# A change to a kernel

A Trainium2 kernel in raw Bass. Each change is traced through the code before it is run; then its result is given, and at the end why.

## The inputs

From the reference program:

~~~python
kernel_name = 'mk_conv_preact_d4_conv_nchw32_r4_dac04b'
~~~

The reference program's inputs, by name, type and shape:

~~~text
x: float32 [16, 32, 64, 64]
L0_conv_weight: float32 [32, 32, 3, 3]
L0_conv_bias: float32 [32]
L1_conv_weight_ih: float32 [96, 96]
L1_conv_bias_ih: float32 [96]
L1_conv_weight_hh: float32 [96, 32]
L1_conv_bias_hh: float32 [96]
L2_conv_w_real: float32 [32, 32, 16, 16]
L2_conv_w_imag: float32 [32, 32, 16, 16]
L3_conv_kernel_re: float32 [32, 32, 64, 33]
L3_conv_kernel_im: float32 [32, 32, 64, 33]
L3_conv_bias: float32 [32, 1, 1]
~~~

## The kernel

This version passes the check below. Parts that the changes do not touch are left out, as marked.

~~~python
import numpy as np
import concourse.bass as bass
from concourse import mybir
from contextlib import ExitStack
F32 = mybir.dt.float32
ALU = mybir.AluOpType
ACT = mybir.ActivationFunctionType
B, C, H, W = 16, 32, 64, 64
HM = 4
H4 = H // HM
P = HM * C
ROWS = H4 * W
KW = W // 2
NYQ = W // 2 + 1
PADK = NYQ + 1
MODES = 16
GB = 4
NG = B // GB
TILE = 2 * HM * B
XT = 2 * B
CHUNK_T = 16
CHUNK = CHUNK_T * XT
NCHUNK = 2 * H * 4 // CHUNK_T
PLANES = 3 * HM * B
EPS = 1e-5
WARM_X, WARM_CONV_NORM, WARM_SCAN_END, WARM_OPERAND, WARM_SQUARES, WARM_NORM = 6, 8, 8, 16, 8, 16
def constants():
# ... lines 28 to 32 left out
    group = np.kron(np.ones((HM, HM)), np.kron(np.eye(C // 2), np.ones((2, 2)))) / (2 * HM)
    fw = np.zeros((2, W, 2, 2, PADK))
    k = np.arange(NYQ)
    at = np.where(k < KW, 8 * (k // 8) + 2 * (k % 4) + (k // 4) % 2, KW)
    for b in range(2):
        fw[b][:, 0, b, at] = cos[:, :NYQ]
        fw[b][:, 1, b, at] = -sin[:, :NYQ]
    fh = np.stack([np.stack([cos, -sin], 1), np.stack([sin, cos], 1)])
    j = np.arange(H)
    row = 4 * (2 * (j // 8) + j % 2) + (j // 2) % 4
# ... lines 43 to 49 left out
    iw = np.concatenate([np.kron(np.eye(2), back_r), np.kron(np.eye(2), back_i)])
    parts = dict(ident=ident, fw=fw.reshape(P, -1), fh=fh.reshape(P, -1), ih=ih, iw=iw)
    return group.astype(np.float32), {k: v.astype(np.float32) for k, v in parts.items()}
KEPT_COLS = dict(ident=P, ih=P, iw=2 * W)
FORWARD_COLS = dict(fw=4 * PADK, fh=2 * H)
def program(nc, x, conv_w, conv_b, scan_wi, scan_wh, scan_b, w2, w3, w9, out_b, group_d, const_d, out):
    ctx = ExitStack()
    with ctx:
        def sem(name):
            return ctx.enter_context(nc.semaphore(name))
        def sb(name, cols):
            return ctx.enter_context(nc.sbuf_tensor(name, [P, cols], F32))
        image = sb("image", B * ROWS)
        spec = sb("spec", 2 * H * 4 * XT)
        work = sb("work", B * ROWS + 256)
        kept = sb("kept", sum(KEPT_COLS.values()))
# ... lines 66 to 72 left out
        psum = ctx.enter_context(nc.psum_tensor("psum", [P, 8, 512], F32))
        cm = {}
        for buf, widths in ((kept, KEPT_COLS), (forward_m, FORWARD_COLS)):
            at = 0
            for k, n in widths.items():
                cm[k] = buf[:, at:at + n]
                at += n
        at = [0]
        def sm(n):
            at[0] += n
            return small[:, at[0] - n:at[0]]
# ... lines 84 to 99 left out
        bias_s = sm(6)
        PADW = W + 2
        upper = [spec[:, i * H4 * PADW:(i + 1) * H4 * PADW] for i in range(2)]
        lower = [spec[:, (2 + i) * H4 * PADW:(3 + i) * H4 * PADW] for i in range(2)]
        HB = B * H4 // 2
        off = 4 * H4 * PADW
        def scan_buf():
            nonlocal off
            off += HB
            return spec[:, off - HB:off]
        state = [scan_buf() for _ in range(2)]
        upper_e = spec[:, off:off + 4 * HB]
        lower_e = spec[:, off + 4 * HB:off + 8 * HB]
        off += 8 * HB
        def edges_of(h, parity):
            at_ = (2 * parity + h) * HB
            return upper_e[:, at_:at_ + HB], lower_e[:, at_:at_ + HB]
        gr, gz, pre1, pre2, keep, mix = [[scan_buf() for _ in range(2)] for _ in range(6)]
        gn = [psum[:, 4 * h + 2, HB:2 * HB] for h in range(2)]
        bias_z = spec[:, off:off + 4 * C]
        columns = work[:, 0:B * ROWS]
        stage = work[:, 0:4096]
        by_w = work[:, 4096:8192]
        by_h = work[:, 8192:8192 + C * 4 * PADK]
        w2_m = work[:, 12544:16640]
        diag = [work[:, i * CHUNK_T * PLANES:(i + 1) * CHUNK_T * PLANES] for i in range(4)]
        w3_m = [w2_m[:, 1024 * i:1024 + 1024 * i] for i in range(4)]
        spec9 = conv_m[:, 0:16 * XT]
        squares = [diag[3][:, CHUNK * (i + 1):CHUNK * (i + 2)] for i in range(4)] \
            + [scan_m[:, CHUNK * (i % 2):CHUNK * (i % 2) + CHUNK] for i in range(4)]
        l2_copy = diag[3][:, 0:CHUNK]
        nyq = matrices[:, 0:2 * H * B]
        t_sum = psum[:, 6, :]
        t_pool = matrices[:, 2 * H * B:2 * H * B + H * B // 2]
        ystage = work[:, 0:4096]
        by_kh = work[:, 4096:8192]
        by_kw = work[:, 8192:12288]
        x_first = [sem(f"x_first{u}") for u in range(GB)]
        x_in = [None] + [sem(f"x_in{j}") for j in range(1, NG)]
        conv_w_in, scan_w_in, group_in, const_in = map(sem, ("conv_w_in", "scan_w_in", "group_in", "const_in"))
        conv_b_in, small_in = sem("conv_b_in"), sem("small_in")
        w2_in = sem("w2_in")
        w3_in = [sem(f"w3_in{i}") for i in range(4)]
        conv_zeroed, scan_zeroed, pads_zeroed, eps_set = map(sem, ("conv_zeroed", "scan_zeroed", "pads_zeroed", "eps_set"))
        table_in = sem("table_in")
        half0, half1 = sem("half0"), sem("half1")
        carried = sem("carried")
        stat0, stat1 = sem("stat0"), sem("stat1")
        sum0, sum1 = sem("sum0"), sem("sum1")
        dev0, dev1 = sem("dev0"), sem("dev1")
        norm_act, norm_pool = sem("norm_act"), sem("norm_pool")
        conv_done, conv_added = sem("conv_done"), sem("conv_added")
        columns_ready, last_columns = sem("columns_ready"), sem("last_columns")
        bias_spread, bias_turned, bias_written = map(sem, ("bias_spread", "bias_turned", "bias_written"))
        cur_first = [sem(f"cur_first{h}") for h in range(2)]
        cur_in = [sem(f"cur_in{parity}") for parity in range(2)]
        state_ready = [sem(f"state_ready{h}") for h in range(2)]
        sedge_ready = [sem(f"sedge_ready{h}") for h in range(2)]
        h_sum = [sem(f"h_sum{h}") for h in range(2)]
        lower_ready = [sem(f"lower_ready{h}") for h in range(2)]
        r_sum, z_sum, n_sum = [[sem(f"{g}_sum{h}") for h in range(2)] for g in "rzn"]
        r_gate, z_gate, n_gate = [[sem(f"{g}_gate{h}") for h in range(2)] for g in "rzn"]
        reset_done = [sem(f"reset_done{h}") for h in range(2)]
        pre_ready = [sem(f"pre_ready{h}") for h in range(2)]
        keep_ready = [sem(f"keep_ready{h}") for h in range(2)]
        mix_ready = [sem(f"mix_ready{h}") for h in range(2)]
        added = [sem(f"added{h}") for h in range(2)]
        staged = [sem(f"staged{q}") for q in range(2)]
        t_done, t_act, t_dve = sem("t_done"), sem("t_act"), sem("t_dve")
        w_done, w_act, w_dve = sem("w_done"), sem("w_act"), sem("w_dve")
        h_done, h_act, h_dve = sem("h_done"), sem("h_act"), sem("h_dve")
        half2 = sem("half2")
        stat2, sum2, dev2 = sem("stat2"), sem("sum2"), sem("dev2")
        stat3, sum3, dev3 = sem("stat3"), sem("sum3"), sem("dev3")
        diag_zeroed = sem("diag_zeroed")
        l2_pos, l2_pool, l2_neg = sem("l2_pos"), sem("l2_pool"), sem("l2_neg")
        l2_done, l2_moved = sem("l2_done"), sem("l2_moved")
        l2_added, l2_pool_added = sem("l2_added"), sem("l2_pool_added")
        sq_done, sq_summed = sem("sq_done"), sem("sq_summed")
        pos_ready, pos_pool, neg_ready = sem("pos_ready"), sem("pos_pool"), sem("neg_ready")
        mix_done, y_moved = sem("mix_done"), sem("y_moved")
        nyq_moved, sym, sym_pool = sem("nyq_moved"), sem("sym"), sem("sym_pool")
        ystaged = sem("ystaged")
        a_done, a_act, a_dve = sem("a_done"), sem("a_act"), sem("a_dve")
        b_done, b_act, b_dve = sem("b_done"), sem("b_act"), sem("b_dve")
        c_done, image_done = sem("c_done"), sem("image_done")
        stored = sem("stored")
        def steps_mean(n):
            return 1 + n + 2
        def steps_var(n):
            return steps_mean(n) + 3
        def steps_all(n):
            return steps_var(n) + 2
        KGN = steps_all(GB)
        EXTRA0 = steps_all(1) + steps_all(GB - 1) - KGN
        HALF_ADDED = 4 + 15 - 4
        L2_ADDED = 3 + 2 * HALF_ADDED
        STAT3 = 12
        ENERGY = 8.0 / (H * W) ** 2
        ds = bass.ds
        def images(j, n=GB):
            return image[:, ds(j * (GB * ROWS), n * ROWS)]
        def sc0_ready(j, u):
            return steps_all(1) if j is None and u == 0 else EXTRA0 + KGN * (1 if j is None else j + 1)
        def rows_of(buf, u):
            return buf[u % 2].rearrange("p (h w) -> p h w", w=PADW)[:, :, 1:1 + W]
        def source(j, u):
            return image[:, ds(j * (GB * ROWS) + u * ROWS, ROWS)].rearrange("p (h w) -> p h w", w=W)
        def to_cols(op, j, u, cols, *func, **kw_):
            dst = columns.rearrange("p (w b h) -> p w b h", b=B, h=H4)[:, cols, ds(j * GB + u, 1), :] \
                .rearrange("p w o h -> p (o h) w")
            src = image[:, ds(j * (GB * ROWS) + u * ROWS, ROWS)].rearrange("p (h w) -> p h w", w=W)[:, :, cols]
            return op(dst, src, *func, **kw_)
        def to_stage(copy, j, q, *func, rows_=slice(0, H4)):
            src = images(j)[:, q * 2 * ROWS:(q + 1) * 2 * ROWS].rearrange("p (b h w) -> p b h w", b=2, w=W)
            dst = stage[:, q * 2 * ROWS:(q + 1) * 2 * ROWS].rearrange("p (h b w) -> p b h w", b=2, w=W)
            return copy(dst[:, :, rows_], src[:, :, rows_], *func)
        def by_channel(copy, dst, n, *func):
            to = dst.rearrange("p (c m e) -> p m c e", m=P, e=2)[:, 16 * n:16 * n + 16]
            return copy(to, psum[:, n, :].rearrange("p (m c e) -> p m c e", m=16, e=2), *func)
        def to_by_h(copy, k, q, ri, *func):
            banks, chans = (2, 3) if k < 5 else (1, 2)
            at_ = (2 * k + 4) % 8
            src = psum[H * q:H * q + H, at_:at_ + banks, 0:4 * PADK * chans] \
                .rearrange("p n (c r m e) -> p n c r m e", c=chans, r=2, e=2)[:, :, :, ri]
            dst = by_h[H * ri:H * ri + H, :].rearrange("p (q m c e) -> p q m c e", q=2, c=C, e=2) \
                [:, q, :, 6 * k:6 * k + banks * chans].rearrange("p m (n c) e -> p n c m e", n=banks)
            return copy(dst, src, *func)
        def to_spectrum(copy, j, n, *func):
            if n < 8:
                g, t = n // 4, n % 4
                src = psum[:, n, :].rearrange("p (b r k) -> p b r k", b=GB, r=2)
                dst = spec[:, :].rearrange("p (g k t r b) -> p g t b r k", g=2, k=H, t=4, r=2)
                dst = dst[:, g, t, ds(j * GB, GB)]
            else:
                src = psum[:, 0, 0:2 * 16 * GB].rearrange("p (b r k) -> p b r k", b=GB, r=2)
                dst = spec9.rearrange("p (k r b) -> p b r k", k=16, r=2)[:, ds(j * GB, GB)]
            return copy(dst, src, *func)
        rstd_bank = psum[:, 5, 256:256 + B]
        def positive(multiply, slot, m, columns_, dev):
            src = columns_[C * m:C * m + C, :].rearrange("p (t r b) -> p t r b", r=2, b=B)
            dst = diag[slot][C * m:C * m + C, :].rearrange("p (t k q b) -> p t k q b", k=3, q=4, b=B)[:, :, 1:3, m, :]
            scale = dev[C * m:C * m + C, :].unsqueeze(1).unsqueeze(1).broadcast_to([C, CHUNK_T, 2, B])
            return multiply(dst, src, scale, ALU.mult)
        def negated(multiply, slot, m, columns_, dev):
            src = columns_[C * m:C * m + C, :].rearrange("p (t r b) -> p t r b", r=2, b=B)[:, :, 1]
            dst = diag[slot][C * m:C * m + C, :].rearrange("p (t k q b) -> p t k q b", k=3, q=4, b=B)[:, :, 0, m, :]
            scale = dev[C * m:C * m + C, :].unsqueeze(1).broadcast_to([C, CHUNK_T, B])
            return multiply(dst, src, scale, ALU.mult)
        def negative(activation, slot, m):
            d = diag[slot][C * m:C * m + C, :].rearrange("p (t k q b) -> p t k q b", k=3, q=HM, b=B)
            return activation(d[:, :, 0, m, :], d[:, :, 2, m, :], ACT.Copy, scale=-1.0)
        def chunk(c):
            return spec[:, ds(c * CHUNK, CHUNK)]
        def low_result(t, m, half):
            return psum[C * t:C * t + C, 2 * half:2 * half + 2, :] \
                .rearrange("p n (k r q b) -> p (n k) r q b", k=4, r=2, q=4)[:, :, :, m, :]
        def low_copy(m, half):
            return l2_copy[C * m:C * m + C, half * CHUNK // 2:(half + 1) * CHUNK // 2] \
                .rearrange("p (k r b) -> p k r b", r=2, b=B)
        def add_low(add, t, m, half):
            res = low_copy(m, half) if t == 3 else low_result(t, m, half)
            low = spec[C * m:C * m + C, 2 * half * CHUNK:2 * (half + 1) * CHUNK] \
                .rearrange("p (k t r b) -> p k t r b", t=4, r=2, b=B)[:, :, t]
            return add(low, low, res, ALU.add)
        ON_POOL = [(3, m) for m in range(HM)]
        def symmetrise_step(add, ri, half_b, t_buf, k):
            part = slice(half_b * (B // 2), (half_b + 1) * (B // 2))
            y0 = spec[0:C, 0:H * 4 * XT].rearrange("p (k r q b) -> p k r q b", r=2, q=4, b=B)[:, :, ri, 0, part]
            n32 = nyq[0:C, :].rearrange("p (r k b) -> p r k b", r=2, b=B)[:, 1 - ri, :, part]
            ts = t_buf[0:C, :].rearrange("p (k b) -> p k b", b=B // 2)
            back_ = slice(H - 1, 0, -1)
            mirror = ALU.add if ri == 0 else ALU.subtract
            if k == 0:
                return add(ts[:, 1:H], y0[:, 1:H], y0[:, back_], mirror)
            if k == 1:
                return add(ts[:, 0:1], y0[:, 0:1], y0[:, 0:1], mirror)
            if k == 2:
                return add(ts, ts, n32, ALU.subtract if ri == 0 else ALU.add)
            if k == 3:
                return add(y0[:, 1:H], ts[:, 1:H], n32[:, back_], ALU.add)
            return add(y0[:, 0:1], ts[:, 0:1], n32[:, 0:1], ALU.add)
        BY_ACT, BY_DVE = (0, 1, 3, 4, 6, 7), (2, 5)
        T_ORDER = (4, 6, 0, 2, 5, 7, 1, 3)
        def to_kw(copy, k, x_, ri, *func):
            src = psum[H * x_:H * x_ + H, 2 * k:2 * k + 2, :].rearrange("p n (o r h e) -> p (n o) r h e", o=4, r=2, e=2)[:, :, ri]
            dst = by_kw[H * ri:H * ri + H, :].rearrange("p (x h o e) -> p x o h e", x=2, o=C, e=2)[:, x_, 8 * k:8 * k + 8]
            return copy(dst, src, *func)
        block = ctx.enter_context(nc.Block())
        @block.sync
        def _(sp):
            for u in range(GB):
                sp.dma_start(image[:, u * ROWS:(u + 1) * ROWS], x[:, u * ROWS:(u + 1) * ROWS]).then_inc(x_first[u], 16)
            sp.wait_ge(conv_w_in, 16 * 6)
            for j in range(1, NG):
                sp.dma_start(images(j), x[:, j * GB * ROWS:(j + 1) * GB * ROWS]).then_inc(x_in[j], 16)
            sp.wait_ge(scan_zeroed, 1)
            sv = scan_m[:, :].rearrange("p (k m) -> p k m", m=P)
            for hi in range(HM):
                lo, up = max(0, hi - 1), min(HM, hi + 2)
                sp.dma_start(sv[C * hi:C * hi + C, 0:3, C * lo:C * up],
                             scan_wi[:, :, C * (lo - hi + 1):C * (up - hi + 1)]).then_inc(scan_w_in, 16)
                sp.dma_start(sv[C * hi:C * hi + C, 3:5, C * hi:C * hi + C], scan_wh[:, 0:2]).then_inc(scan_w_in, 16)
                sp.dma_start(sv[C * hi:C * hi + C, 6, C * hi:C * hi + C], scan_wh[:, 2]).then_inc(scan_w_in, 16)
# ... lines 304 to 307 left out
            SIDES = ((upper_e, slice(0, P // 2)), (lower_e, slice(P // 2, P)))
            def first_current(h):
                for e, q in SIDES:
                    sp.dma_start(e[q, 2 * HB + h * HB:2 * HB + (h + 1) * HB],
                                 columns[q, 2 * HB + h * HB:2 * HB + (h + 1) * HB]).then_inc(cur_first[h], 16)
            def current(w, parity):
                for e, q in SIDES:
                    sp.dma_start(e[q, parity * 2 * HB:(parity + 1) * 2 * HB],
                                 columns[q, ds(w * (2 * HB), 2 * HB)]).then_inc(cur_in[parity], 16)
            sp.wait_ge(pads_zeroed, 12)
            sp.wait_ge(columns_ready, B // 2)
# ... lines 319 to 339 left out
            with sp.Fori(1, NCHUNK // 4) as q:
                for i in range(4):
                    sp.wait_ge(mix_done, q * 4 + (i - 2))
                    slot = (i + 1) % 4
                    sp.dma_start(w3_m[slot], w3[:, ds(q * 4096 + i * 1024, 1024)]).then_inc(w3_in[slot], 16)
            with sp.Fori(0, NG - 1) as j:
                sp.wait_ge(image_done, j * 16 + 16)
                sp.dma_start(out[:, ds(j * (GB * ROWS), GB * ROWS)], images(j)).then_inc(stored, 16)
            last = (NG - 1) * GB * ROWS
            for i in range(4):
# ... lines 350 to 354 left out
        def _(pool):
            pool.dma_start(group_m[:, :], group_d).then_inc(group_in, 16)
            for hm in range(HM):
                q = slice(C * hm, C * hm + C)
                pool.dma_start(bias_c[q, :], conv_b).then_inc(conv_b_in, 16)
            for hm in range(HM):
                q = slice(C * hm, C * hm + C)
                pool.dma_start(bias_o[q, :], out_b).then_inc(small_in, 16)
                pool.dma_start(bias_s[q, :], scan_b).then_inc(small_in, 16)
            nc.gpsimd.memset(scan_m[:, :], 0.0).then_inc(scan_zeroed, 1)
            def normalise_parts(j, u, first=False):
# ... lines 366 to 368 left out
                up, lo, x_ = rows_of(upper, u), rows_of(lower, u), source(j, u)
                parts = ((slice(P - C, P), up[P - C:P, 1:H4], x_[P - C:P, 0:H4 - 1]),
                         (slice(C, 2 * C), lo[C:2 * C], x_[C:2 * C]),
                         (slice(0, C), lo[0:C, 0:H4 - 1], x_[0:C, 1:H4]))
                for i, (q, to, of) in enumerate(parts):
                    before = 3 * (j * GB + u) + i
                    if before:
                        pool.wait_ge(norm_pool, before)
                    nc.gpsimd.tensor_scalar(to, of, sc0[j % 2][q, u:u + 1], sh0[j % 2][q, u:u + 1],
                                            ALU.mult, ALU.add).then_inc(norm_pool, 1)
            pool.wait_ge(scan_zeroed, 1)
# ... lines 380 to 385 left out
            def lower_edge(h, parity):
                return edges_of(h, parity)[1].rearrange("p (b h) -> p b h", h=H4)[0:C, :, 0:H4 - 1]
            def below(buf):
                return buf.rearrange("p (b h) -> p b h", h=H4)[0:C, :, 1:H4]
            def add_state(h, w):
                col = image[:, h * (B // 2 * ROWS):(h + 1) * (B // 2 * ROWS)] \
                    .rearrange("p (n w) -> p n w", w=W)[:, :, ds(w, 1)]
                nc.gpsimd.tensor_tensor(col, col, state[h].unsqueeze(2), ALU.add).then_inc(added[h], 1)
            def scan_step(h, w, parity):
                pool.wait_ge(keep_ready[h], w)
                pool.wait_ge(mix_ready[h], w)
                nc.gpsimd.tensor_tensor(lower_edge(h, parity), below(mix[h]), below(keep[h]),
                                        ALU.subtract).then_inc(lower_ready[h], 1)
                pool.wait_ge(state_ready[h], w + 1)
                add_state(h, w)
# ... lines 401 to 467 left out
            with pool.Fori(2, NG) as j:
                pool.wait_ge(a_done, j * 8)
                nc.gpsimd.tensor_copy(ystage.rearrange("p (n b) -> p n b", b=GB),
                                      spec[:, :].rearrange("p (n b) -> p n b", b=B)[:, :, ds(j * GB, GB)]
                                      ).then_inc(ystaged, 1)
        @block.tensor
        def _(pe):
            mm = nc.tensor.matmul
            cv = conv_m[:, :].rearrange("p (k m) -> p k m", m=P)
            sv = scan_m[:, :].rearrange("p (k m) -> p k m", m=P)
            def keep_warm(n, data):
                for _ in range(n):
                    mm(psum[:, 4, 0:P], data, data, start=True, stop=True)
            def sum0_of(lo, n, need):
                pe.wait_ge(stat0, need)
                mm(psum[:, 7, 2 * lo:2 * (lo + n)], group_m[:, :], mv0[:, 2 * lo:2 * (lo + n)],
                   start=True, stop=True).then_inc(sum0, 1)
            def sum1_of(lo, n, need):
                pe.wait_ge(stat1, need)
                mm(psum[:, 6, 2 * lo:2 * (lo + n)], group_m[:, :], mv1[:, 2 * lo:2 * (lo + n)],
                   start=True, stop=True).then_inc(sum1, 1)
            def conv_group(j, first, last):
                for u in range(GB):
# ... lines 491 to 495 left out
                    for half in range(2):
# ... lines 497 to 499 left out
                        for kx in range(3):
                            for i, rows_ in enumerate(both):
                                o = slice(i * (P // 2), (i + 1) * (P // 2))
                                last_mm = mm(psum[o, n % 4, :], cv[:, kx, o], rows_[:, 8 * half:8 * half + 8, kx:kx + W],
                                             start=kx == 0, stop=kx == 2)
                        last_mm.then_inc(conv_done, 1)
# ... lines 506 to 518 left out
            pe.wait_ge(bias_spread, 4)
            for g in range(4):
                for row in (C, 2 * C):
                    last = mm(psum[row:row + C, 5, P * g:P * g + P], bias_z[:, C * g:C * g + C], cm["ident"],
                              start=True, stop=True)
            last.then_inc(bias_turned, 1)
            conv_group(NG - 1, False, True)
            sum1_of(0, GB - 1, (NG - 1) * KGN + steps_mean(GB - 1))
            keep_warm(WARM_CONV_NORM, group_m)
            sum1_of(GB - 1, 1, (NG - 1) * KGN + steps_all(GB - 1) + steps_mean(1))
            keep_warm(WARM_CONV_NORM, group_m)
            HALVES = [slice(i * (P // 2), (i + 1) * (P // 2)) for i in range(2)]
            def from_state(h, w, g):
                if g == 0:
                    pe.wait_ge(state_ready[h], w)
                for o in HALVES:
                    mm(psum[o, 4 * h + g, 0:HB], sv[:, g, o], state[h], start=True, stop=False)
            def from_edges(h, g, parity, starts=False):
                for o, e in zip(HALVES, edges_of(h, parity)):
                    last = mm(psum[o, 4 * h + g, 0:HB], sv[:, 3 + g, o], e, start=starts, stop=True)
                return last
            def half_step(h, w, parity, nth):
                from_state(h, w, 0)
                from_state(h, w, 2)
                if nth is None:
                    pe.wait_ge(cur_first[h], 32)
                else:
                    pe.wait_ge(cur_in[parity], nth * 32)
                pe.wait_ge(sedge_ready[h], w)
                pe.wait_ge(lower_ready[h], w)
                from_edges(h, 0, parity).then_inc(r_sum[h], 1)
                from_edges(h, 3, parity, True).then_inc(h_sum[h], 1)
                from_edges(h, 2, parity).then_inc(n_sum[h], 1)
                from_state(h, w, 1)
                from_edges(h, 1, parity).then_inc(z_sum[h], 1)
            pe.wait_ge(scan_w_in, 16 * 14)
            pe.wait_ge(bias_written, 2)
            pe.wait_ge(conv_added, 2 * B)
            half_step(0, 1, 1, None)
            pe.wait_ge(stat1, (NG - 1) * KGN + steps_all(GB - 1) + steps_all(1))
            half_step(1, 1, 1, None)
            with pe.Fori(0, (W - 4) // 4) as i:
                for k in range(4):
                    for h in range(2):
                        half_step(h, i * 4 + (k + 2), k % 2, i * 2 + (k // 2 + 1))
            for w in (W - 2, W - 1):
                for h in range(2):
                    half_step(h, w, w % 2, w // 2)
            bw = by_w.rearrange("p (c m e) -> p m c e", m=P, e=2)
            bh = by_h.rearrange("p (b k c e) -> p b e k c", b=GB, c=C, e=2)
            sg = stage.rearrange("p (q h b w) -> p q h b w", q=2, b=2, w=W)
            pe.wait_ge(const_in, 32)
            pe.wait_ge(r_gate[1], W - 1)
            keep_warm(WARM_SCAN_END, cm["ident"])
            for h in range(2):
                pe.wait_ge(z_gate[h], W - 1)
                pe.wait_ge(pre_ready[h], W - 1)
            def transposes(j, first=False):
                for n in range(8):
                    if first and n % 2 == 0 and n < 4:
                        pe.wait_ge(staged[0], 1 + n // 2)
                    elif n % 4 == 0:
                        pe.wait_ge(staged[n // 4], j + (2 if n == 0 else 1))
                    if not first and n % 2 == 0:
                        pe.wait_ge(w_act, j * 12 + (n - 6))
                        pe.wait_ge(w_dve, j * 12 + (n - 6))
                    for i in range(4):
                        h4 = 4 * (n % 4) + i
                        last = nc.tensor.transpose(psum[:, n, P * i:P * i + P], sg[:, n // 4, h4, :, :], cm["ident"])
                    last.then_inc(t_done, 1)
            def over_w(j, first):
                pe.wait_ge(t_act, j * 6 + 6)
                pe.wait_ge(t_dve, j * 2 + 2)
                for k in range(6):
                    if not first and k < 3:
                        pe.wait_ge(h_act, j * 6 + (k - 2))
                        if k < 2:
                            pe.wait_ge(h_dve, j * 3 + (k - 1))
                    if k >= 4:
                        pe.wait_ge(w_act, j * 12 + 2 * (k - 3))
                        pe.wait_ge(w_dve, j * 12 + 2 * (k - 3))
                    for c in range(6 * k, min(6 * k + 6, C)):
                        last = mm(psum[:, (c // 3 + 4) % 8, 4 * PADK * (c % 3):4 * PADK * (c % 3) + 4 * PADK],
                                  bw[:, :, c // 2, c % 2], cm["fw"],
                                  start=True, stop=True)
                    last.then_inc(w_done, 1)
            def over_h(j, last_group=False):
                pe.wait_ge(w_act, j * 12 + 12)
                pe.wait_ge(w_dve, j * 12 + 12)
                for n in range(8):
                    if not last_group:
                        if n in BY_DVE:
                            pe.wait_ge(t_dve, j * 2 + (3 + BY_DVE.index(n)))
                        else:
                            pe.wait_ge(t_act, j * 6 + (7 + BY_ACT.index(n)))
                    for b in range(GB):
                        last = mm(psum[:, n, 2 * H * b:2 * H * b + 2 * H], bh[:, b, n % 2, 4 * (n // 2):4 * (n // 2) + 4], cm["fh"],
                                  start=True, stop=True)
                    last.then_inc(h_done, 1)
                if last_group:
                    pe.wait_ge(h_act, j * 6 + 2)
                    pe.wait_ge(stat2, B + 2)
                    mm(psum[:, 1, 0:2 * B], group_m, mv, start=True, stop=True).then_inc(sum2, 1)
                pe.wait_ge(h_act, j * 6 + 1)
                fh = cm["fh"].rearrange("p (r k) -> p r k", r=2)
                for b in range(GB):
                    for q in range(4):
                        last = mm(psum[C * q:C * q + C, 0, 32 * b:32 * b + 32], bh[:, b, 0, KW // 2],
                                  fh[:, :, 16 * q:16 * q + 16], start=True, stop=True)
                last.then_inc(h_done, 1)
            transposes(0, True)
            over_w(0, True)
            transposes(1)
            over_h(0)
            with pe.Fori(1, NG - 1) as j:
                over_w(j, False)
                transposes(j + 1)
                over_h(j)
            over_w(NG - 1, False)
            over_h(NG - 1, True)
            def tiles(weights, planes, bank, done, starts=True):
                wt = weights.rearrange("p (t r o) -> p t r o", r=2, o=C)
                pl = planes.rearrange("p (t m) -> p t m", m=PLANES)
                for k in range(CHUNK_T // 4):
                    for r, from_, to in ((0, 64, 192), (1, 0, 128)):
                        for q in range(4):
                            o = psum[C * q:C * q + C, bank, TILE * k:TILE * k + TILE]
                            t = 4 * k + q
                            last = mm(o, wt[:, t, r, :], pl[:, t, from_:to], start=starts and k == 0 and r == 0,
                                      stop=r == 1, skip_group_check=True)
                last.then_inc(done, 1)
            def sum_squares(s_):
                pe.wait_ge(sq_done, s_ + 2 + s_ // 4)
                mm(psum[:, 6 + s_ // 4, :], group_m, squares[s_], start=s_ % 4 == 0, stop=s_ % 4 == 3
                   ).then_inc(sq_summed, 1)
            pe.wait_ge(h_act, 6 * NG - 1)
            keep_warm(WARM_OPERAND, cm["ident"])
            pe.wait_ge(w2_in, 16)
            for c in range(4):
                pe.wait_ge(l2_pos, 3 * (c + 1))
                pe.wait_ge(l2_pool, 2 * (c + 1))
                pe.wait_ge(l2_neg, 3 * (c + 1))
                tiles(w2_m[:, 1024 * c:1024 * c + 1024], diag[c % 2], c, l2_done)
            for s_ in range(4):
                sum_squares(s_)
            pe.wait_ge(stat3, 1)
            mm(psum[:, 5, 0:B], group_m, delta, start=True, stop=True).then_inc(sum3, 1)
            for s_ in range(4, 8):
                if s_ == 6:
                    keep_warm(WARM_SQUARES, cm["ident"])
                sum_squares(s_)
            keep_warm(WARM_NORM, cm["ident"])
            def mix(s_, slot, bank, weights_in, y_needed, starts=True):
                pe.wait_ge(w3_in[slot], weights_in)
                pe.wait_ge(pos_ready, s_ * 3 + 3)
                pe.wait_ge(pos_pool, s_ * 2 + 2)
                pe.wait_ge(neg_ready, s_ * 3 + 3)
                if y_needed is not None:
                    pe.wait_ge(y_moved, y_needed)
                tiles(w3_m[slot], diag[slot], bank, mix_done, starts)
# ... lines 679 to 688 left out
            def back_transposes(j, first):
                if first:
                    src = spec[:, :].rearrange("p (g k r q b) -> p g k r q b", g=2, k=H, r=2, q=4)
                    pe.wait_ge(nyq_moved, 8)
                    pe.wait_ge(sym, 10)
                    pe.wait_ge(sym_pool, 10)
                else:
                    src = ys
                    pe.wait_ge(ystaged, j + 1)
                for i_, n in enumerate(T_ORDER if first else range(8)):
# ... lines 699 to 704 left out
                    for i in range(4):
                        last = nc.tensor.transpose(psum[:, n, P * i:P * i + P], src[:, g, :, :, i, b], cm["ident"])
                    last.then_inc(a_done, 1)
            def back(j, first, last_group=False):
                pe.wait_ge(a_act, j * 6 + 6)
                pe.wait_ge(a_dve, j * 2 + 2)
                for n in range(8):
                    if not first:
                        pe.wait_ge(image_done, j * 16 + (2 * n - 14))
                    for i in range(4):
                        last = mm(psum[:, n, P * i:P * i + P], kh[:, :, 2 * n + i // 2, i % 2], cm["ih"],
                                  start=True, stop=True)
                    last.then_inc(b_done, 1)
# ... lines 718 to 721 left out
                for n in range(8):
# ... lines 723 to 727 left out
                    for i in range(2):
                        for x_ in range(2):
                            at_ = 256 * i + 128 * x_
                            last = mm(psum[:, n, at_:at_ + 128], kwv[:, x_, n, i], cm["iw"], start=True, stop=True)
                    last.then_inc(c_done, 1)
            back_transposes(0, True)
# ... lines 734 to 738 left out
        def _(act):
            a = nc.scalar.activation
            def deviation(d, v_, lo, n, stat_sem, need, dev_sem):
                act.wait_ge(stat_sem, need)
                a(d[:, lo:lo + n], v_[:, lo:lo + n], ACT.Sqrt, bias=eps_c).then_inc(dev_sem, 1)
            def normalise(j, u, first=False):
                act.wait_ge(stat0, sc0_ready(None if first else j, u))
                if not (first and u < 2):
                    act.wait_ge(conv_done, j * 8 + 2 * (u - 1))
                up, lo, x_ = rows_of(upper, u), rows_of(lower, u), source(j, u)
                for to, of, q in ((up, x_, slice(0, P - C)), (lo, x_, slice(2 * C, P))):
                    a(to[q], of[q], ACT.Identity, scale=sc0[j % 2][q, u:u + 1], bias=sh0[j % 2][q, u:u + 1]).then_inc(norm_act, 1)
            def to_columns(j, images_):
                for u in images_:
                    to_cols(a, j, u, slice(0, W), ACT.Identity, scale=sc1[:, u:u + 1],
                            bias=sh1[:, u:u + 1]).then_inc(columns_ready, 1)
            def conv_group(j, first, last):
# ... lines 756 to 773 left out
            for hi in range(HM):
                lo, up = max(0, hi - 1), min(HM, hi + 2)
                act.dma_start(cv[C * hi:C * hi + C, 0:3, C * lo:C * up],
                              conv_w[:, :, C * (lo - hi + 1):C * (up - hi + 1)]).then_inc(conv_w_in, 16)
# ... lines 778 to 789 left out
            turned = psum[:, 5, 0:4 * P].rearrange("p (k m) -> p k m", m=P)
            for row, o in ((C, slice(P // 2, P)), (2 * C, slice(0, P // 2))):
                a(sv[row:row + C, 3:7, o], turned[row:row + C, :, o], ACT.Copy).then_inc(bias_written, 1)
            conv_group(NG - 1, False, True)
# ... lines 794 to 800 left out
            act.wait_ge(stat1, before + steps_all(1))
            to_cols(a, NG - 1, GB - 1, slice(0, W // 2), ACT.Identity, scale=sc1[:, GB - 1:GB],
                    bias=sh1[:, GB - 1:GB]).then_inc(columns_ready, 1)
            def state_edges(h, w, parity):
                act.wait_ge(state_ready[h], w + 1)
                s = state[h].rearrange("p (b h) -> p b h", h=H4)
                up = edges_of(h, parity)[0].rearrange("p (b h) -> p b h", h=H4)
                a(up[P - C:P, :, 1:H4], s[P - C:P, :, 0:H4 - 1], ACT.Copy).then_inc(sedge_ready[h], 1)
            def reset_gate(h, w):
                act.wait_ge(r_sum[h], w)
                a(gr[h], psum[:, 4 * h, 0:HB], ACT.Sigmoid).then_inc(r_gate[h], 1)
            def update_gate(h, w):
                act.wait_ge(z_sum[h], w)
                a(gz[h], psum[:, 4 * h + 1, 0:HB], ACT.Sigmoid).then_inc(z_gate[h], 1)
            def candidate(h, w):
                act.wait_ge(pre_ready[h], w)
                a(gn[h], pre2[h], ACT.Tanh).then_inc(n_gate[h], 1)
            def scan_step(w, parity):
                reset_gate(0, w)
                state_edges(1, w - 1, parity)
                update_gate(0, w)
                candidate(0, w)
                reset_gate(1, w)
                state_edges(0, w, 1 - parity)
                update_gate(1, w)
                candidate(1, w)
# ... lines 827 to 834 left out
            for i in range(2):
                to_stage(a, 0, 0, ACT.Copy, rows_=slice(8 * i, 8 * i + 8)).then_inc(staged[0], 1)
            act.wait_ge(added[1], W)
            def move_by_w(j):
                for i, n in enumerate(BY_ACT):
                    act.wait_ge(t_done, j * 8 + (n + 1))
                    by_channel(a, by_w, n, ACT.Copy).then_inc(t_act, 1)
            def forward(j, last_group=False):
                for k in range(6):
# ... lines 844 to 862 left out
            def square(s_):
                if s_ >= 6:
                    act.wait_ge(sq_summed, s_ - 1)
                buf = squares[s_]
                a(buf, chunk(s_ % 4), ACT.Square).then_inc(sq_done, 1)
                if s_ % 4 == 0:
                    act.wait_ge(sq_done, s_ + 1 + s_ // 4)
                    a(buf[0:C, 0:B], buf[0:C, 0:B], ACT.Copy, scale=0.5).then_inc(sq_done, 1)
# ... lines 871 to 890 left out
            def negatives(s_, slot):
                for m in range(3):
                    act.wait_ge(pos_ready, s_ * 3 + (m + 1))
                    negative(a, slot, m).then_inc(neg_ready, 1)
            def move_y(c, i, need):
                act.wait_ge(mix_done, need)
                a(chunk(c), psum[:, i, :], ACT.Copy).then_inc(y_moved, 1)
            def move_nyquist(t):
                src = psum[C * t:C * t + C, 4, :].rearrange("p (k r q b) -> p r q k b", k=4, r=2, q=4)
                dst = nyq[0:C, :].rearrange("p (r q k t b) -> p r q k t b", r=2, q=4, k=4, b=B)
                for ri in range(2):
                    a(dst[:, ri, :, :, t], src[:, ri], ACT.Copy).then_inc(nyq_moved, 1)
            def full(q, with_nyquist=False):
                for i in range(4):
                    if with_nyquist:
                        move_nyquist(i)
                    negatives(q * 4 + (i + 1), (i + 1) % 4)
                    if i == 0:
                        move_y(q * 4 - 1, 3, q * 4 + 1)
                    else:
                        move_y(q * 4 + (i - 1), i - 1, q * 4 + (i + 1))
# ... lines 912 to 923 left out
            def move_transposes(j, order):
                for i, n in enumerate(order):
                    if i in BY_ACT:
                        act.wait_ge(a_done, j * 8 + (i + 1))
                        by_channel(a, by_kh, n, ACT.Copy).then_inc(a_act, 1)
            def move_kh(j):
                for k in range(4):
                    act.wait_ge(b_done, j * 8 + (2 * k + 2))
                    for ri in range(2):
                        to_kw(a, k, 0, ri, ACT.Copy).then_inc(b_act, 1)
            yv = ystage.rearrange("p (n b) -> p n b", b=GB)
            sv_ = spec[:, :].rearrange("p (n b) -> p n b", b=B)
            move_transposes(0, T_ORDER)
            a(yv[:, 0:512], sv_[:, 0:512, GB:2 * GB], ACT.Copy).then_inc(ystaged, 1)
# ... lines 938 to 942 left out
        def _(dve):
            v = nc.vector
            def chain(norm, lo, n, base):
                half_sem, stat_sem, sum_sem, dev_sem, bnv, mv_, gs_, sq_, var_, dev_in, bank, scale, shifted = norm
                cols = slice(lo, lo + n)
                m = mv_.rearrange("p (u k) -> p u k", k=2)[:, cols]
                g = gs_.rearrange("p (u k) -> p u k", k=2)[:, cols]
                q = sq_[:, cols]
                count = [0]
                def step(ins):
                    count[0] += 1
                    ins.then_inc(stat_sem, 1)
                def settle():
                    dve.wait_ge(stat_sem, base + count[0])
                def to_mean(halves):
                    dve.wait_ge(half_sem, halves)
                    step(v.memset(q, 0.0))
                    for u in range(lo, lo + n):
                        step(v.bn_aggr(mv_[:, 2 * u:2 * u + 2], bnv[:, 12 * u:12 * u + 12]))
                    settle()
                    step(v.tensor_tensor(q, m[:, :, 0], m[:, :, 0], ALU.mult))
                    settle()
                    step(v.tensor_tensor(m[:, :, 1], m[:, :, 1], q, ALU.add))
                    assert count[0] == steps_mean(n)
                def to_var(sums):
                    dve.wait_ge(sum_sem, sums)
                    step(v.tensor_copy(gs_[:, 2 * lo:2 * (lo + n)], psum[:, bank, 2 * lo:2 * (lo + n)]))
                    settle()
                    step(v.tensor_tensor(q, g[:, :, 0], g[:, :, 0], ALU.mult))
                    settle()
                    step(v.tensor_tensor(var_[:, cols], g[:, :, 1], q, ALU.subtract))
                    assert count[0] == steps_var(n)
                def to_scale(devs):
                    dve.wait_ge(dev_sem, devs)
                    step(v.reciprocal(scale[:, cols], dev_in[:, cols]))
                    settle()
                    step(v.scalar_tensor_tensor(out=shifted[:, cols], in0=g[:, :, 0], scalar=-1.0, in1=scale[:, cols],
                                                op0=ALU.mult, op1=ALU.mult))
                    settle()
                    assert count[0] == steps_all(n)
# ... lines 983 to 985 left out
            def half_stats(bnv, half_sem, j, u, halves=(0, 1)):
                for k in [2 * u + half for half in halves]:
                    at_ = 6 * (k % 8)
                    v.bn_stats(bnv[:, at_:at_ + 6],
                               image[:, ds(j * (GB * ROWS) + 512 * k, 512)]).then_inc(half_sem, 1)
            def add_conv(j, u, halves=(0, 1)):
                for half in halves:
                    dve.wait_ge(conv_done, j * 8 + (2 * u + half + 1))
                    part = image[:, ds(j * (GB * ROWS) + (2 * u + half) * 512, 512)]
                    v.scalar_tensor_tensor(out=part, in0=psum[:, (2 * u + half) % 4, :], scalar=bias_c[:, 0:1],
                                           in1=part, op0=ALU.add, op1=ALU.add).then_inc(conv_added, 1)
# ... lines 997 to 1074 left out
            one[2](NG + 1)
            to_cols(v.tensor_scalar, NG - 1, GB - 1, slice(W // 2, W), sc1[:, GB - 1:GB], sh1[:, GB - 1:GB],
                    ALU.mult, ALU.add).then_inc(last_columns, 1)
            for h in range(2):
# ... lines 1079 to 1081 left out
            def new_state(h, w):
# ... lines 1083 to 1089 left out
                dve.wait_ge(lower_ready[h], w)
                v.scalar_tensor_tensor(out=keep[h], in0=gz[h], scalar=1.0, in1=columns[:, ds(w * (2 * HB) + h * HB, HB)],
                                       op0=ALU.subtract, op1=ALU.mult).then_inc(keep_ready[h], 1)
                dve.wait_ge(n_gate[h], w)
# ... lines 1094 to 1107 left out
            def step2(ins):
                n2[0] += 1
                ins.then_inc(stat2, 1)
            def settle2():
                dve.wait_ge(stat2, n2[0])
            m16 = mv.rearrange("p (b k) -> p b k", k=2)
            g16 = gs.rearrange("p (b k) -> p b k", k=2)
            def mean_of_all():
                dve.wait_ge(half2, 32)
                for b in range(B):
                    step2(v.bn_aggr(mv[:, 2 * b:2 * b + 2], bn[:, 12 * b:12 * b + 12]))
                settle2()
                step2(v.tensor_tensor(sq, m16[:, :, 0], m16[:, :, 0], ALU.mult))
                settle2()
                step2(v.tensor_tensor(m16[:, :, 1], m16[:, :, 1], sq, ALU.add))
                assert n2[0] == B + 2
            def variance_of_all():
                dve.wait_ge(sum2, 1)
                step2(v.tensor_copy(gs, psum[:, 1, 0:2 * B]))
                settle2()
                step2(v.tensor_tensor(sq, g16[:, :, 0], g16[:, :, 0], ALU.mult))
                settle2()
                step2(v.tensor_tensor(var, g16[:, :, 1], sq, ALU.subtract))
                assert n2[0] == B + 5
            def move_by_w(j):
                for n in BY_DVE:
                    dve.wait_ge(t_done, j * 8 + (n + 1))
                    by_channel(v.tensor_copy, by_w, n).then_inc(t_dve, 1)
            def forward(j, last_group=False):
                for k in range(6):
# ... lines 1138 to 1142 left out
                for k in range(8):
                    v.bn_stats(bn[:, ds(j * 48 + 6 * k, 6)],
                               image[:, ds(j * (GB * ROWS) + 512 * k, 512)]).then_inc(half2, 1)
                    if not last_group and k in (3, 5, 7):
                        dve.wait_ge(h_done, j * 9 + (k + 1))
# ... lines 1148 to 1164 left out
            settle2()
            dc = spec[0:C, 0:B]
            step2(v.tensor_tensor(dc, dc, shift[0:C, :], ALU.subtract))
            step2(v.tensor_scalar(neg_rstd, rstd, -1.0, None, ALU.mult))
# ... lines 1169 to 1177 left out
            res = psum[:, 0:4, :].rearrange("p n (k r q b) -> p (n k) r q b", k=4, r=2, q=4)
            col0 = spec[0:C, 0:H * 4 * XT].rearrange("p (k t r b) -> p k t r b", t=4, r=2, b=B)[:, :, 0]
            o = res[0:C, :, :, 0, :]
            for half_ in range(2):
# ... lines 1182 to 1190 left out
                lo, hi = (1, 8) if half_ == 0 else (8, MODES)
                for sign, ri, dst in ((0.5, 0, col0[:, lo:hi, 0, :]), (0.5, 1, col0[:, lo:hi, 1, :]),
                                      (0.5, 0, col0[:, H - lo:H - hi:-1, 0, :]),
                                      (-0.5, 1, col0[:, H - lo:H - hi:-1, 1, :])):
                    v.scalar_tensor_tensor(out=dst, in0=o[:, lo:hi, ri, :], scalar=sign, in1=dst,
                                           op0=ALU.mult, op1=ALU.add).then_inc(l2_added, 1)
                for t in range(3):
# ... lines 1198 to 1201 left out
            def step3(ins):
                n3[0] += 1
                ins.then_inc(stat3, 1)
            def settle3():
                dve.wait_ge(stat3, n3[0])
# ... lines 1207 to 1231 left out
            def positives(s_, slot, columns_, need):
                if need is not None:
                    dve.wait_ge(mix_done, need)
                for m in range(3):
                    positive(v.tensor_tensor, slot, m, columns_, rstd_bank).then_inc(pos_ready, 1)
            def full(q):
                for i in range(4):
                    positives(None, (i + 1) % 4, chunk(q * 4 + i), q * 4 + (i - 2))
            def symmetrise(ri, half_b, before):
                for k in range(5):
                    if k >= 2:
                        dve.wait_ge(sym, before + min(k, 3))
                    symmetrise_step(v.tensor_tensor, ri, half_b, t_sum, k).then_inc(sym, 1)
                dve.wait_ge(sym, before + 5)
# ... lines 1246 to 1257 left out
            def move_transposes(j, order):
                for i, n in enumerate(order):
                    if i in BY_DVE:
                        dve.wait_ge(a_done, j * 8 + (i + 1))
                        by_channel(v.tensor_copy, by_kh, n).then_inc(a_dve, 1)
            def move_kh(j):
                for k in range(4):
                    dve.wait_ge(b_done, j * 8 + (2 * k + 2))
                    for ri in range(2):
                        to_kw(v.tensor_copy, k, 1, ri).then_inc(b_dve, 1)
            def add_result(j):
                for n in range(8):
                    dve.wait_ge(c_done, j * 8 + (n + 1))
                    for i in range(2):
                        part = images(j).rearrange("p (b h w) -> p h b w", b=GB, w=W)[:, 2 * n + i]
                        res = psum[:, n, 256 * i:256 * i + 256].rearrange("p (b w) -> p b w", b=GB)
                        v.scalar_tensor_tensor(out=part, in0=res, scalar=bias_o[:, 0:1], in1=part,
                                               op0=ALU.add, op1=ALU.add).then_inc(image_done, 1)
            yv = ystage.rearrange("p (n b) -> p n b", b=GB)
            sv_ = spec[:, :].rearrange("p (n b) -> p n b", b=B)
            move_transposes(0, T_ORDER)
            dve.wait_ge(y_moved, NCHUNK)
# ... lines 1280 to 1286 left out
def kernel(x, L0_conv_weight, L0_conv_bias, L1_conv_weight_ih, L1_conv_bias_ih, L1_conv_weight_hh,
# ... lines 1288 to 1290 left out
    def rows(a, n=P):
        return np.ascontiguousarray(a).reshape(n, -1)
# ... lines 1293 to 1309 left out
    args = [nc.dram_tensor(f"{n}_dram", a.shape, F32, kind="ExternalInput").ap() for n, a in arrays.items()]
    args.append(nc.dram_tensor("out_dram", [P, B * ROWS], F32, kind="ExternalOutput").ap())
# ... lines 1312 to 1316 left out
~~~

## The check

Each version is built for the chip and then run in the instruction-level simulator with its race detector on. The run must end, and the outputs must be finite and agree with the reference within bounds. A version can fail by a data race, a semaphore race, a deadlock, NaN or inf, wrong values, a read of memory that it has not written, or a refusal by the build. The simulator fills memory that was never written with NaN and refuses most reads of bytes that still belong to an earlier tile.

## Change 1, to the kernel above

~~~diff
--- before.py
+++ after.py
@@ -167,6 +167,7 @@
         staged = [sem(f"staged{q}") for q in range(2)]
         t_done, t_act, t_dve = sem("t_done"), sem("t_act"), sem("t_dve")
         w_done, w_act, w_dve = sem("w_done"), sem("w_act"), sem("w_dve")
+        w_half = sem("w_half")
         h_done, h_act, h_dve = sem("h_done"), sem("h_act"), sem("h_dve")
         half2 = sem("half2")
         stat2, sum2, dev2 = sem("stat2"), sem("sum2"), sem("dev2")
@@ -228,9 +229,9 @@
         def to_spectrum(copy, j, n, *func):
             if n < 8:
                 g, t = n // 4, n % 4
-                src = psum[:, n, :].rearrange("p (b r k) -> p b r k", b=GB, r=2)
-                dst = spec[:, :].rearrange("p (g k t r b) -> p g t b r k", g=2, k=H, t=4, r=2)
-                dst = dst[:, g, t, ds(j * GB, GB)]
+                src = psum[:, n, :].rearrange("p (b r k) -> p k r b", b=GB, r=2)
+                dst = spec[:, :].rearrange("p (g k t r b) -> p g t k r b", g=2, k=H, t=4, r=2)
+                dst = dst[:, g, t, :, :, ds(j * GB, GB)]
             else:
                 src = psum[:, 0, 0:2 * 16 * GB].rearrange("p (b r k) -> p b r k", b=GB, r=2)
                 dst = spec9.rearrange("p (k r b) -> p b r k", k=16, r=2)[:, ds(j * GB, GB)]
@@ -586,10 +587,14 @@
                         h4 = 4 * (n % 4) + i
                         last = nc.tensor.transpose(psum[:, n, P * i:P * i + P], sg[:, n // 4, h4, :, :], cm["ident"])
                     last.then_inc(t_done, 1)
+            fw = cm["fw"].rearrange("p (r b k) -> p b r k", r=2, b=2)
             def over_w(j, first):
-                pe.wait_ge(t_act, j * 6 + 6)
-                pe.wait_ge(t_dve, j * 2 + 2)
-                for k in range(6):
+                def one_image(b, c):
+                    rows_ = slice(W * b, W * b + W)
+                    to = psum[:, (c // 3 + 4) % 8, 4 * PADK * (c % 3):4 * PADK * (c % 3) + 4 * PADK] \
+                        .rearrange("p (r b k) -> p b r k", r=2, b=2)
+                    return mm(to[:, b], bw[rows_, :, c // 2, c % 2], fw[rows_, b], start=True, stop=True)
+                def straight(k):
                     if not first and k < 3:
                         pe.wait_ge(h_act, j * 6 + (k - 2))
                         if k < 2:
@@ -597,11 +602,25 @@
                     if k >= 4:
                         pe.wait_ge(w_act, j * 12 + 2 * (k - 3))
                         pe.wait_ge(w_dve, j * 12 + 2 * (k - 3))
-                    for c in range(6 * k, min(6 * k + 6, C)):
-                        last = mm(psum[:, (c // 3 + 4) % 8, 4 * PADK * (c % 3):4 * PADK * (c % 3) + 4 * PADK],
-                                  bw[:, :, c // 2, c % 2], cm["fw"],
-                                  start=True, stop=True)
+                    for c in range(6 * k, min(6 * k + 3, C)):
+                        last = one_image(0, c)
+                        if c + 3 < C:
+                            last = one_image(1, c + 3)
+                    last.then_inc(w_half, 1)
+                def crossed(k):
+                    pe.wait_ge(w_half, j * 6 + (k + 1))
+                    for c in range(6 * k, min(6 * k + 3, C)):
+                        last = one_image(1, c)
+                        if c + 3 < C:
+                            last = one_image(0, c + 3)
                     last.then_inc(w_done, 1)
+                pe.wait_ge(t_act, j * 6 + 6)
+                pe.wait_ge(t_dve, j * 2 + 2)
+                straight(0)
+                for k in range(1, 6):
+                    straight(k)
+                    crossed(k - 1)
+                crossed(5)
             def over_h(j, last_group=False):
                 pe.wait_ge(w_act, j * 12 + 12)
                 pe.wait_ge(w_dve, j * 12 + 12)
~~~

### Trace

1. The hunks, in order.
- Hunk 1 adds the semaphore `w_half`.
- Hunk 2 reorders the dims of `src` (PSUM bank n) and `dst` (`spec`) in `to_spectrum` for n < 8, from (b r k) to (k r b).
- Hunk 3 adds the view `fw` and `one_image(b, c)`: a matmul over partitions 64b..64b+63 of `by_w` and `fw`, into bank `(c // 3 + 4) % 8`. It moves the `t_act`/`t_dve` waits.
- Hunk 4 replaces the k loop by `straight(k)` (increments `w_half`) and `crossed(k)` (waits on `w_half`, increments `w_done`), interleaved.

2. Semaphore count. The printed `sem` calls before the change come to roughly 120, and one more stays below the 256 on the core, of which some are reserved.

3. `to_spectrum`. `src` is `[128, k=64, r=2, b=4]` with steps 1, 64, 128; 4·2·64 = 512 fills the bank. `dst` after `[:, g, t, :, :, ds(j*GB, GB)]` is `[128, 64, 2, 4]` with steps 128, 16, 1, since 2·64·4·2·16 = 16384 = `2 * H * 4 * XT`. Element (b, r, k) lands at the same address as before, with three free dims on each side. The data and bytes touched are unchanged.

4. Values of `one_image`. `PADK` = 34, so a channel takes 136 columns and three take 408 of 512. `constants` writes `fw[b][:, 0, b, at]` and `fw[b][:, 1, b, at]`, so rows 64b..64b+63 are non-zero only in the columns with that b. The old 128-row product at column (r, b, k) therefore equals the 64-row product over `rows_`. `to[:, b]` is `[128, 2, 34]` with r step 68, matching `fw[rows_, b]`. Both SBUF operands start at partition 0 or 64, a legal row-tile position. Each has `start=True, stop=True`. The Trainium skill, page "PSUM — Partial Sum Buffer", states that such a start clears written-bits and not data, so the other image's columns survive.

5. Coverage. For k = 0, `straight` writes image 0 of c = 0, 1, 2 (bank 4) and image 1 of c = 3, 4, 5 (bank 5). `crossed` writes the complements. For k = 5 the range is c = 30, 31 and `c + 3 < C` fails. `straight(5)` writes image 0 and `crossed(5)` image 1, both in bank (10 + 4) % 8 = 6. Every (b, c) is written once.

6. Banks per k: k=0: 4, 5; k=1: 6, 7; k=2: 0, 1; k=3: 2, 3; k=4: 4, 5; k=5: 6. Issue order: S0, S1, C0, S2, C1, S3, C2, S4, C3, S5, C4, C5.

7. Semaphore counts. `w_half` gains 6 per group, and `crossed(k)` waits for `j*6 + k + 1`, the increment of S(k) issued earlier: j=0: 1..6; j=3: 19..24. `w_done` still gains 6 per group, in k order.

8. Can the reordering deadlock? S4 waits `w_act >= j*12 + 2` and the same on `w_dve`, the two copies of k = 0; these need `w_done` = j*6+1 from C0, already issued. S5 waits for `j*12 + 4`, the k = 1 copies, which need C1, already issued. S0..S2 wait on `h_act`, `h_dve` of group j−1: for j = 1, `h_act` 4, 5, 6 and `h_dve` 2, 3. These are spectrum copies behind `h_done` of `over_h(0)`, issued before `over_w(1)`. The ACT and DVE bodies of `forward` are left out. The totals 6 and 3 at k = 2 and k = 1 are the group's full counts, so they do not depend on the new `w_done`. No cycle shows.

9. Readers against writers. `to_by_h` for k reads banks `(2*k + 4) % 8` and, for k < 5, the next, after `w_done`. C(k) is the last writer of those banks, and the Trainium skill, page "TensorE: Matmul & The Clock Gate", states that matmuls start and end in program order, so the increment on `last` covers S(k) and C(k). While ACT and DVE read k = 0 (banks 4, 5), PE runs S2, C1, S3, C2 on banks 0, 1, 6, 7, 2, 3; S4 then holds on `w_act`/`w_dve`. While k = 1 is read (6, 7), PE runs S3, C2, S4, C3, and S5 holds. C(k) follows S(k) and inherits its waits. Earlier readers are covered as before: `t_act >= j*6+6` and `t_dve >= j*2+2` precede S0, and the `h_*` waits sit on S0, S1 and S2, the first writers of banks 4, 5, 6, 7, 0 and 1, ahead of S3 on banks 2 and 3. Bank 0, read last for `spec9`, is first written by S2, after all 6 and 3.

10. Row tiles. The change introduces two row tiles, b = 0 (rows 0..63) and b = 1 (rows 64..127). The PSUM page of step 4 warns that different row tiles must not write one bank at once and that software must synchronise them. Queue order alone does not serve. Each output spans all 128 partitions, so all quadrants are involved. Writes per phase as (tile → bank):
- S(k): tile 0 → A(k), tile 1 → B(k).
- C(k): tile 1 → A(k), tile 0 → B(k).
Within a phase the two tiles use different banks. S(k) against C(k) is ordered by `pe.wait_ge(w_half, j * 6 + (k + 1))`.

11. Bank reuse across k. C0 writes tile 1 → bank 4 and tile 0 → bank 5; S4 writes tile 0 → bank 4 and tile 1 → bank 5. S4 waits on `w_act >= j*12+2`, which follows copies that waited for `w_done` of C0, so a semaphore chain orders them. C1 (tile 1 → 6) against S5 (tile 0 → 6) is ordered likewise by `j*12 + 4`. S0 against S4 is covered by the same chain. Neighbours in the stream use disjoint banks: S4 (4, 5), C3 (2, 3), S5 (6), C4 (4, 5), C5 (6). C5 waits for S5 through `w_half` = j*6+6.

12. Row tiles against full-height instructions. Before S0: for j = 0 the transposes wrote all banks and are closed by `t_act`/`t_dve`. For j ≥ 1 the `over_h` writes are closed through `h_act`/`h_dve` for banks 4..7 and 0; banks 1..3 fall under the full counts reached at S2. After C5, `transposes(j+1)` waits `w_act`, `w_dve >= (j+1)*12 + n − 6`. For j+1 = 1: n=0 needs 6 (k ≤ 2, banks 0, 1), n=2 needs 8 (k=3), n=4 needs 10 (k=4, banks 4, 5), n=6 needs 12 (k=5). Each lies behind `w_done` of the last writer of that bank. The overwrite of `by_w` follows `t_done`, from transposes behind those waits; bank 0's copy into `by_w` covers channels still read by C5 only if ordering fails, and the transpose is a matmul issued after C5, so it completes after it. `over_h` for the last group waits for `j*12 + 12`.

13. Weighing. Values, shapes and counts agree with the old code, and no wait cycle appears. The riskiest new access is the pair of row-tile writes into one bank, S(k) then C(k), closed by `pe.wait_ge(w_half, j * 6 + (k + 1))`, with reuse at k = 4, 5 closed by the `w_act`/`w_dve` waits. The remaining doubt is the unprinted part of `forward`. The version is expected to pass.

Verdict before the run: it passes the check (chance of passing: 82 in 100).

### Result

The version passed the check. It also gave the right result on a Trainium2 chip.

## Why change 1 passed

A near version failed with a data race:

~~~text
PsumBankConflict: PSUM bank conflict (core 0): PE WRITE(psum) and the earlier PE WRITE(psum) both use PSUM bank 4, partitions 0-31, and nothing orders them: the earlier instruction is PE instruction #2037 and engine PE is only synchronized with PE instructions through #2036. PSUM collision: two Tensor Engine matmuls from different row tiles (stationary operands at SBUF partitions 0 and 64, tiling mode 64x128) write the same PSUM bank quadrant (partitions 0-127 and 0-127) without ordering. The PE array runs different row tiles of one tiling mode concurrently; on trn2 this is NRT error 1004 (PSUM_COLLISION) at 4 or more fp32 columns per matmul and silently wrong sums at 1-2 columns.
[cut]
~~~

From that version to this one (the hunks that bear on the fault; one other is left out):

~~~diff
--- before.py
+++ after.py
@@ -168,4 +168,5 @@
         t_done, t_act, t_dve = sem("t_done"), sem("t_act"), sem("t_dve")
         w_done, w_act, w_dve = sem("w_done"), sem("w_act"), sem("w_dve")
+        w_half = sem("w_half")
         h_done, h_act, h_dve = sem("h_done"), sem("h_act"), sem("h_dve")
         half2 = sem("half2")
@@ -589,7 +590,10 @@
             fw = cm["fw"].rearrange("p (r b k) -> p b r k", r=2, b=2)
             def over_w(j, first):
-                pe.wait_ge(t_act, j * 6 + 6)
-                pe.wait_ge(t_dve, j * 2 + 2)
-                for k in range(6):
+                def one_image(b, c):
+                    rows_ = slice(W * b, W * b + W)
+                    to = psum[:, (c // 3 + 4) % 8, 4 * PADK * (c % 3):4 * PADK * (c % 3) + 4 * PADK] \
+                        .rearrange("p (r b k) -> p b r k", r=2, b=2)
+                    return mm(to[:, b], bw[rows_, :, c // 2, c % 2], fw[rows_, b], start=True, stop=True)
+                def straight(k):
                     if not first and k < 3:
                         pe.wait_ge(h_act, j * 6 + (k - 2))
@@ -599,11 +603,23 @@
                         pe.wait_ge(w_act, j * 12 + 2 * (k - 3))
                         pe.wait_ge(w_dve, j * 12 + 2 * (k - 3))
-                    for c in range(6 * k, min(6 * k + 6, C)):
-                        to = psum[:, (c // 3 + 4) % 8, 4 * PADK * (c % 3):4 * PADK * (c % 3) + 4 * PADK] \
-                            .rearrange("p (r b k) -> p b r k", r=2, b=2)
-                        for b in range(2):
-                            rows_ = slice(W * b, W * b + W)
-                            last = mm(to[:, b], bw[rows_, :, c // 2, c % 2], fw[rows_, b], start=True, stop=True)
+                    for c in range(6 * k, min(6 * k + 3, C)):
+                        last = one_image(0, c)
+                        if c + 3 < C:
+                            last = one_image(1, c + 3)
+                    last.then_inc(w_half, 1)
+                def crossed(k):
+                    pe.wait_ge(w_half, j * 6 + (k + 1))
+                    for c in range(6 * k, min(6 * k + 3, C)):
+                        last = one_image(1, c)
+                        if c + 3 < C:
+                            last = one_image(0, c + 3)
                     last.then_inc(w_done, 1)
+                pe.wait_ge(t_act, j * 6 + 6)
+                pe.wait_ge(t_dve, j * 2 + 2)
+                straight(0)
+                for k in range(1, 6):
+                    straight(k)
+                    crossed(k - 1)
+                crossed(5)
             def over_h(j, last_group=False):
                 pe.wait_ge(w_act, j * 12 + 12)
~~~

The change splits each 128-row matmul of `over_w` into two 64-row ones, `bw[rows_, ...]` at partitions 0 and 64, each writing all 128 PSUM partitions. The deciding rule is in the Trainium skill, page "PSUM — Partial Sum Buffer": different row tiles must not write one bank at once, and software must order them. The message states the same rule.

The near version ran `for b in range(2)` into the same `to`, back to back, with no wait. The message names bank 4 and partitions 0 and 64. It likely means c = 0, b = 0 (#2037) then b = 1, since `(c // 3 + 4) % 8` gives 4. At 2·34 = 68 columns per matmul, page and message both predict error 1004 on a chip (no chip run of that version is shown).

Here `straight(k)` pairs `one_image(0, c)` with `one_image(1, c + 3)`, one bank apart. `crossed(k)` swaps the tiles only after `pe.wait_ge(w_half, j * 6 + (k + 1))`, raised by the last matmul of `straight(k)`. Banks 4, 5 and 6 are reused at k = 4, 5 behind `pe.wait_ge(w_act, j * 12 + 2 * (k - 3))` and its `w_dve` twin. The old kernel already had those `w_act`/`w_dve` waits, for the copies that read the banks, but needed no `w_half`: its `over_w` matmuls spanned all 128 rows.

The trace in hindsight. Step 10 decided it: it named the row-tile rule and closed the same-bank pair with the `w_half` wait, the line the near version lacked. Step 11 closed the reuse at k = 4, 5.

Steps 8, 9, 11 and 12 rested partly on left-out lines of `forward`: that `h_act` and `h_dve` gain 6 and 3 per group, which banks each count frees, and that the `w_act`/`w_dve` copies wait on `w_done`. The passing run settles that doubt for the checker, and the chip run gave the right result.

To carry over. When a full-height matmul is split into row tiles (operands at partitions 0 and 64), list tile and PSUM bank for each matmul in issue order, and check that any two different tiles of one tiling mode writing one bank and quadrant have between them a wait that covers the earlier one, or an explicit drain, including where banks are reused later in the loop.
